# A change to a kernel

A Trainium2 kernel in raw Bass. Each change is traced through the code before it is run; then its result is given, and at the end why.

## The inputs

From the reference program:

~~~python
kernel_name = 'mk_macaron_d1_jaxref_r8_54efab'
_drawn_inputs = setup_inputs
def setup_inputs(seed: int=0):
    np.random.seed(seed)
    _w = jnp.asarray
    def _L0_attn_setup():
        import jax, jax.numpy as jnp
        import numpy as np
        B, S, D, H = (2, 256, 128, 16)
        HD = D // H
        def _rope_cos_sin(seq_len, head_dim, base=10000.0):
            i = jnp.arange(head_dim // 2, dtype=jnp.float32)
            theta = base ** (-2.0 * i / head_dim)
            m = jnp.arange(seq_len, dtype=jnp.float32)
            ang = jnp.outer(m, theta)
            return (jnp.cos(ang), jnp.sin(ang))
        def _apply_rope(x, cos, sin):
            xr = x[..., 0::2]
            xi = x[..., 1::2]
            c = cos[None, :, None, :]
            s = sin[None, :, None, :]
            out_r = xr * c - xi * s
            out_i = xr * s + xi * c
            return jnp.stack([out_r, out_i], axis=-1).reshape(x.shape)
        key = jax.random.key(seed)
        ks = jax.random.split(key, 7)
        sc = 1.0 / np.sqrt(D)
        return {'x': jax.random.normal(ks[0], (B, S, D), dtype=jnp.float32), 'wq_w': jax.random.normal(ks[1], (D, D), dtype=jnp.float32) * sc, 'wq_b': jax.random.normal(ks[2], (D,), dtype=jnp.float32) * 0.01, 'wk_w': jax.random.normal(ks[3], (D, D), dtype=jnp.float32) * sc, 'wk_b': jax.random.normal(ks[4], (D,), dtype=jnp.float32) * 0.01, 'wv_w': jax.random.normal(ks[5], (D, D), dtype=jnp.float32) * sc, 'wv_b': jax.random.normal(ks[6], (D,), dtype=jnp.float32) * 0.01}
    _L0_attn_in = _L0_attn_setup()
    def _L0_ffn_setup():
        import jax, jax.numpy as jnp
        import numpy as np
        key = jax.random.key(seed)
        k1, k2, k3, k4 = jax.random.split(key, 4)
        B, T, M = (4, 256, 128)
        E, F = (16, 512)
        x = jax.random.normal(k1, (B, T, M), dtype=jnp.float32) * 0.02
        Wg = jax.random.normal(k2, (M, E), dtype=jnp.float32) * 0.02
        w1 = jax.random.normal(k3, (E, M, F), dtype=jnp.float32) * 0.02
        w2 = jax.random.normal(k4, (E, F, M), dtype=jnp.float32) * 0.02
        return {'x': x, 'Wg': Wg, 'w1': w1, 'w2': w2}
    _L0_ffn_in = _L0_ffn_setup()
    _d = {'L0_attn_x': _L0_attn_in['x'], 'L0_attn_wq_w': _L0_attn_in['wq_w'], 'L0_attn_wq_b': _L0_attn_in['wq_b'], 'L0_attn_wk_w': _L0_attn_in['wk_w'], 'L0_attn_wk_b': _L0_attn_in['wk_b'], 'L0_attn_wv_w': _L0_attn_in['wv_w'], 'L0_attn_wv_b': _L0_attn_in['wv_b'], 'L0_ffn_Wg': _L0_ffn_in['Wg'], 'L0_ffn_w1': _L0_ffn_in['w1'], 'L0_ffn_w2': _L0_ffn_in['w2']}
    _x0 = _d['L0_attn_x']
    _d['L0_attn_x'] = jax.random.normal(jax.random.fold_in(jax.random.key(seed), 1), (8, 512, 128), dtype=_x0.dtype)
    del _x0
    return _d
def setup_inputs(seed=0):
    import zlib
    import numpy as np
    out = dict(_drawn_inputs(seed))
    spreads = {}
    factors = {'L0_attn_wq_b': 8.0,
     'L0_attn_wk_b': 8.0,
     'L0_attn_wv_b': 5.327,
     'L0_ffn_Wg': 8.0,
     'L0_ffn_w1': 8.0,
     'L0_ffn_w2': 8.0}
    for name, (base, spread) in spreads.items():
        noise = np.random.default_rng([zlib.crc32(name.encode()), seed]).standard_normal(out[name].shape)
        drawn = base * np.exp(spread * noise) if base else spread * noise
        out[name] = jnp.asarray(drawn.astype(out[name].dtype))
    for name, factor in factors.items():
        out[name] = (out[name] * factor).astype(out[name].dtype)
    return out
~~~

## The kernel

This version passes the check below. Parts that the changes do not touch are left out, as marked.

~~~python
from contextlib import ExitStack
import concourse.bass as bass
from concourse import mybir
ALU = mybir.AluOpType
ACT = mybir.ActivationFunctionType
AX = mybir.AxisListType
F32 = mybir.dt.float32
BF16 = mybir.dt.bfloat16
I32 = mybir.dt.int32
U32 = mybir.dt.uint32
P = 128
BATCH, SEQ, D = 8, 512, 128
TOKENS = BATCH * SEQ
TT = SEQ // P
EXPERTS, HID = 16, 512
# ... lines 16 to 19 left out
EPS = 1e-5
NOWHERE = 1 << 20
UNROLL = 4
class Steps:
    def __init__(self, eng, sem, start=0):
        self.eng, self.sem, self.start, self.n = eng, sem, start, 0
    def did(self, instruction):
        instruction.then_inc(self.sem, 1)
        self.n += 1
    def settle(self):
        self.eng.wait_ge(self.sem, self.start + self.n)
ROUTE_STEPS = 15
STAGES = 2
TILES = TOKENS // P
GROUP = 8
GROUPS = TILES // GROUP
TABLE = 2
# ... lines 37 to 47 stand in the diff
ALL_QUADS = BATCH * QUADS
PREPARED = 6
def macaron_block_kernel(nc, x, wq_t, wk_t, wv_t, qk_bias, v_bias, wg, w1, w2, rope, identity, count_mats,
                         expert_iota, token_number, out):
    SCALE = 1.0 / float(HEAD_DIM) ** 0.5
    with ExitStack() as ctx:
        def sb(name, shape, dt):
            return ctx.enter_context(nc.sbuf_tensor(name, shape, dt))
        def sem(name):
            return ctx.enter_context(nc.semaphore(name))
        y_rows = nc.dram_tensor("y_rows", (TOKENS + 1, D), F32).ap()
        slots = nc.dram_tensor("slots", (TOKENS, ROW), F32).ap()
        ident = sb("ident", [P, P], F32)
# ... lines 61 to 74 left out
        minus_half = sb("minus_half", [P, TT], F32)
# ... lines 76 to 80 left out
        first = sb("first", [P, TT], F32)
# ... lines 82 to 105 left out
        weight_of = sb("weight_of", [P, TILES], F32)
# ... lines 107 to 110 left out
        y_row_of = sb("y_row_of", [P, TILES], I32)
# ... lines 112 to 126 left out
        psum = ctx.enter_context(nc.psum_tensor("psum", [P, 8, 512], F32))
        consts_loaded = sem("consts_loaded")
        weights_loaded = sem("weights_loaded")
        w2_loaded = [sem(f"w2_loaded{c}") for c in range(EXPERTS // UNROLL)]
        x_loaded = [sem(f"x_loaded{g}") for g in range(GROUPS)]
        empty_ready = sem("empty_ready")
        slots_cleared = sem("slots_cleared")
        no_row_written = sem("no_row_written")
# ... lines 135 to 154 left out
        weights_ready = sem("weights_ready")
# ... lines 156 to 164 left out
        y_row_ready = sem("y_row_ready")
        slots_gathered = [sem(f"slots_gathered{k}") for k in range(UNROLL)]
        y_written = [sem(f"y_written{k}") for k in range(UNROLL)]
# ... lines 168 to 197 left out
        bias_sb = sb("bias_sb", [P, 4], F32)
        v_bias_sb = sb("v_bias_sb", [P, D], F32)
        rope_sb = sb("rope_sb", [P, 2, SEQ], F32)
        x1_rows = sb("x1_rows", [P, 4, TT, D], F32)
        prep_y = sb("prep_y", [P, 2, TT, D], F32)
        prep_stats = sb("prep_stats", [P, TT, 6], F32)
        prep_moments = sb("prep_moments", [P, TT, 2], F32)
        prep_spread = sb("prep_spread", [P, TT], F32)
        prep_rstd = sb("prep_rstd", [P, TT], F32)
        prep_xn = sb("prep_xn", [P, TT, D], F32)
        prep_xn_t = sb("prep_xn_t", [P, SEQ], F32)
        proj = sb("proj", [P, 4, SEQ], F32)
        turned = sb("turned", [P, 2, SEQ], F32)
        parts = sb("parts", [P, 2, 3, SEQ], BF16)
        v_flat = sb("v_flat", [P, 3, TT, D], F32)
        v_ring = sb("v_ring", [P, QUADS, TT, 4, 32], F32)
        q_ring = sb("q_ring", [P, QUADS, 2, SEQ], BF16)
        k_ring = sb("k_ring", [P, QUADS, 2, SEQ], BF16)
        ident_bf = sb("ident_bf", [P, P], BF16)
        neg_max = sb("neg_max", [P, 2, 2, UNITS], F32)
        shift_rest = sb("shift_rest", [P, 2, UNITS], F32)
        shift_parts = sb("shift_parts", [P, 2, 2, SHIFTS, UNITS], BF16)
        shift_t = sb("shift_t", [2 * SHIFTS * UNITS, P], BF16)
        probs = sb("probs", [P, TT, 4, SEQ], F32)
        out_t = sb("out_t", [P, SEQ], F32)
# ... lines 223 to 225 left out
        x_t = [probs[:, 2, 2 * s:2 * s + 2, :].rearrange("p a c -> p (a c)") for s in range(2)]
        marks = [probs[:, 3, 2 * s:2 * s + 2, :].rearrange("p a c -> p (a c)").bitcast(BF16)
                 .rearrange("p (t c) -> p t c", c=CAP) for s in range(2)]
# ... lines 229 to 234 stand in the diff
        prep_moments_ready = sem("prep_moments_ready")
        prep_rstd_ready = sem("prep_rstd_ready")
        prep_xn_ready = sem("prep_xn_ready")
        v_filled = sem("v_filled")
        ring_cleared = sem("ring_cleared")
        rope_step = sem("rope_step")
        roped = sem("roped")
        first_part_ready = sem("first_part_ready")
        rest_ready = sem("rest_ready")
        second_part_ready = sem("second_part_ready")
        parts_ready = sem("parts_ready")
        parts_written = [sem(f"parts_written{c}") for c in range(2)]
        quad_loaded = [sem(f"quad_loaded{g}") for g in range(QUADS)]
        shift_loaded = sem("shift_loaded")
# ... lines 249 to 253 left out
        shift_kept = sem("shift_kept")
        scores_placed = sem("scores_placed")
        scores_used = sem("scores_used")
        prep_placed = sem("prep_placed")
        prep_kept = sem("prep_kept")
# ... lines 259 to 288 left out
        def invert_group(pool, g):
            pool.wait_ge(all_moments_ready, g + 1)
            nc.gpsimd.tensor_tensor(all_rstd[:, group_tiles(g)], all_spread[:, group_tiles(g)], all_minus_half[:, :],
                                    ALU.pow).then_inc(all_rstd_ready, 1)
# ... lines 293 to 314 left out
        def choose_group(dve, steps, g):
# ... lines 316 to 321 left out
            nc.vector.tensor_tensor(below_of, logits, group_top[:, :].unsqueeze(2).broadcast_to([P, GROUP, EXPERTS]),
                                    ALU.subtract).then_inc(all_below_ready, 1)
# ... lines 324 to 336 left out
        def count_group(pe, g):
            bank, first = 4 + g % 2, GROUP * EXPERTS
# ... lines 339 to 351 left out
        def place_group(dve, steps, g):
# ... lines 353 to 359 left out
            nc.vector.tensor_tensor(carry[:, :], total, carry[:, :], ALU.add).then_inc(carried, 1)
# ... lines 361 to 386 left out
        def weigh_group(dve, g):
            dve.wait_ge(all_exp_ready, g + 1)
            nc.vector.tensor_reduce(group_sum[:, :], group_exp[:, :, :], AX.X, ALU.add).then_inc(sums_read, 1)
# ... lines 390 to 392 left out
            nc.vector.tensor_scalar(weight_of[:, group_tiles(g)], group_sum[:, :], 0.5, None, ALU.mult
                                    ).then_inc(weights_ready, 1)
# ... lines 395 to 404 left out
        def find_y_rows(pool, g):
# ... lines 406 to 410 left out
            nc.gpsimd.tensor_scalar(group_over[:, :], all_loc[:, tiles], float(CAP), float(2 * NO_ROW),
                                    ALU.is_ge, ALU.mult).then_inc(row_step, 1)
            pool.wait_ge(row_step, 4 * g + 2)
            nc.gpsimd.tensor_tensor(group_base[:, :], group_base[:, :], all_loc[:, tiles], ALU.add).then_inc(row_step, 1)
            pool.wait_ge(row_step, 4 * g + 3)
            nc.gpsimd.tensor_tensor(group_base[:, :], group_base[:, :], group_over[:, :], ALU.add).then_inc(row_step, 1)
# ... lines 417 to 641 left out
        def keep_slots_turned(act, n, k):
            act.wait_ge(slot_xn_t_placed, n + 1)
            nc.scalar.copy(slot_xn_t[:, k % 2, :], psum[:, k % 2, 0:CAP]).then_inc(slot_xn_t_ready, 1)
# ... lines 645 to 650 left out
        def scatter_rows(pool, n):
            k = n % UNROLL
            pool.wait_ge(y_used, n + 1)
            for s in range(ST):
                pool.indirect_dma_start(
# ... lines 656 to 658 left out
                    oob_is_err=False).then_inc(rows_written[k], 16)
        def write_y(sp, n):
            k = n % UNROLL
            sp.wait_ge(y_used, n + 1)
            sp.dma_start(y_rows[n * CAP:(n + 1) * CAP, :].rearrange("(s p) c -> p s c", p=P), new_rows[:, k, :, 0:D]
                         ).then_inc(y_written[k], 16)
# ... lines 665 to 689 left out
        def pe_experts(pe, layer):
            first, last = layer * EXPERTS, (layer + 1) * EXPERTS
# ... lines 692 to 698 left out
        def act_experts(act, layer):
            first, last = layer * EXPERTS, (layer + 1) * EXPERTS
# ... lines 701 to 703 left out
            for n in range(first, last):
# ... lines 705 to 710 left out
                if n == 6:
                    act.wait_ge(empty_ready, 4)
                    act.dma_start(y_rows[TOKENS:TOKENS + 1, :], empty[0:1, 0:D]).then_inc(no_row_written, 16)
                    clear_slots(act)
        def dve_experts(dve, layer):
            first, last = layer * EXPERTS, (layer + 1) * EXPERTS
# ... lines 717 to 741 left out
        RING_ORDER = ring_order()
        RING_AT = {item: at for at, item in enumerate(RING_ORDER)}
        def ring_bank(item):
            return 2 + 2 * (RING_AT[item] % 3)
        def wait_ring(pe, item):
            if RING_AT[item] >= 3:
                kind, q, j = RING_ORDER[RING_AT[item] - 3]
                pe.wait_ge(scores_used if kind == "scores" else max_used, q * UNITS + j + 1)
# ... lines 750 to 777 left out
        def bench_done(what):
            kind, n = what[:2]
            if kind == "weighed":
                return o_kept, n + 1
            if kind == "shift":
                return shift_kept, n + 1
            if kind == "sums":
                return attended_ready, n + 1
            if kind == "tokens":
                return xn_t_ready, n + 1
            if kind == "logits":
                return below_ready, n + 1
            if kind == "counts":
                return route_step, route_start(n) + 9
            return prep_kept, n * PREPARED + {"turn": 1, "project": 2 + what[-1], "v": PREPARED}[kind]
        BENCH_ORDER = bench_order()
        BENCH = dict(BENCH_ORDER)
        BENCH |= {("turn", 0): 2, ("v", 0): 7} | {("project", 0, c): 3 + c for c in range(4)}
        def wait_bench(pe, what):
            at = BENCH_ORDER.index((what, BENCH[what])) if (what, BENCH[what]) in BENCH_ORDER else 0
            for earlier, bank in reversed(BENCH_ORDER[:at]):
                if bank == BENCH[what]:
                    pe.wait_ge(*bench_done(earlier))
                    return
        def load_x1(sp, n):
            if n >= 4:
# ... lines 804 to 825 stand in the diff
        def add_first_y(dve, n):
            wait_y(dve, n)
            for t in range(TT):
                i = nc.vector.scalar_tensor_tensor(x1_rows[:, n % 4, t, :], prep_y[:, n % 2, t, :],
# ... lines 830 to 835 stand in the diff
                                    weight_of[:, n * TT:(n + 1) * TT].unsqueeze(2).broadcast_to([P, TT, D]), ALU.mult
                                    ).then_inc(y_weighed, 1)
            pool.wait_ge(y_weighed, n - 1)
            nc.gpsimd.tensor_tensor(x1_rows[:, n % 4, :, :], x1_rows[:, n % 4, :, :], prep_y[:, n % 2, :, :], ALU.add
# ... lines 840 to 865 stand in the diff
            i.then_inc(prep_xn_ready, 1)
        def prep_turn(pe, n):
            pe.wait_ge(prep_xn_ready, n + 1)
            wait_bench(pe, ("turn", n))
            for t in range(TT):
                i = nc.tensor.transpose(psum[:, BENCH["turn", n], t * P:(t + 1) * P], prep_xn[:, t, :], ident[:, :])
            i.then_inc(prep_placed, 1)
        def prep_keep_turned(act, n):
            act.wait_ge(prep_placed, n * PREPARED + 1)
            nc.scalar.copy(prep_xn_t[:, :], psum[:, BENCH["turn", n], :]).then_inc(prep_kept, 1)
        def project(pe, n, c):
            pe.wait_ge(prep_kept, n * PREPARED + 1)
            wait_bench(pe, ("project", n, c))
            w = (wq_sb, wk_sb)[c // 2][:, c % 2, :]
            nc.tensor.matmul(psum[:, BENCH["project", n, c], :], w, prep_xn_t[:, :], start=True, stop=True
                             ).then_inc(prep_placed, 1)
        def keep_projection(act, n, c):
            act.wait_ge(prep_placed, n * PREPARED + 2 + c)
            if n > 0:
                act.wait_ge(roped, (n - 1) * 2 + 1 + c // 2)
            nc.scalar.activation(proj[:, c, :], psum[:, BENCH["project", n, c], :], ACT.Identity,
                                 bias=bias_sb[:, c:c + 1]).then_inc(prep_kept, 1)
        def project_v(pe, n):
            pe.wait_ge(prep_kept, n * PREPARED + 1)
            wait_bench(pe, ("v", n))
            for t in range(TT):
                i = nc.tensor.matmul(psum[:, BENCH["v", n], t * D:(t + 1) * D], prep_xn_t[:, t * P:(t + 1) * P],
                                     wv_sb[:, :], start=True, stop=True)
            i.then_inc(prep_placed, 1)
        def keep_v(act, n):
            act.wait_ge(prep_placed, (n + 1) * PREPARED)
            if n >= 3:
                act.wait_ge(v_filled, (n - 2) * QUADS)
            nc.scalar.copy(v_flat[:, n % 3, :, :], psum[:, BENCH["v", n], :].rearrange("p (t d) -> p t d", t=TT)
                           ).then_inc(prep_kept, 1)
        def rotate(eng, unit, n, c):
            eng.wait_ge(prep_kept, n * PREPARED + 3 + 2 * c)
# ... lines 903 to 952 stand in the diff
            if q >= QUADS:
                pool.wait_ge(o_placed, q - QUADS + 1)
            nc.gpsimd.tensor_tensor(
                v_ring[:, g, :, :, 0:HEAD_DIM],
                v_flat[:, n % 3, :, 32 * g:32 * g + 32].rearrange("p t (h d) -> p t h d", h=4),
                v_bias_sb[:, 32 * g:32 * g + 32].rearrange("p (h d) -> p h d", h=4).unsqueeze(1)
                .broadcast_to([P, TT, 4, HEAD_DIM]), ALU.add).then_inc(v_filled, 1)
        def max_pair(pe, q, j):
            n, g = divmod(q, QUADS)
            pair, tile = divmod(j, TT)
            if j == 0:
                pe.wait_ge(quad_loaded[g], (n + 1) * 64)
            wait_ring(pe, ("max", q, j))
            for par in range(2):
                rows = slice(64 * par, 64 * par + ROWS)
                i = nc.tensor.matmul(psum[:, ring_bank(("max", q, j)) + par, :],
# ... lines 969 to 971 left out
        def take_max(dve, q, j):
# ... lines 973 to 975 left out
            dve.wait_ge(max_placed, q * UNITS + j + 1)
            nc.vector.tensor_reduce(neg_max[:, q % 2, :, j], psum[:, bank:bank + 2, :], AX.X, ALU.max,
                                    negate=True).then_inc(max_used, 1)
        def split_shift(pool, q):
            largest, parts_of = neg_max[:, q % 2, :, :], shift_parts[:, q % 2, :, :, :]
            pool.wait_ge(max_used, (q + 1) * UNITS)
# ... lines 982 to 990 left out
            nc.gpsimd.tensor_tensor(parts_of[:, :, 2, :], shift_rest[:, :, :], parts_of[:, :, 1, :], ALU.subtract
                                    ).then_inc(shift_ready, 1)
        def turn_shift(pe, q):
            pe.wait_ge(shift_ready, q + 1)
            wait_bench(pe, ("shift", q))
            nc.tensor.matmul(psum[0:2 * SHIFTS * UNITS, BENCH["shift", q], 0:P],
                             shift_parts[:, q % 2, :, :, :].rearrange("p a i j -> p (a i j)"), ident_bf[:, :],
                             start=True, stop=True).then_inc(shift_placed, 1)
        def keep_shift(act, q):
            act.wait_ge(shift_placed, q + 1)
# ... lines 1001 to 1012 stand in the diff
            if j == 0:
                pe.wait_ge(shift_loaded, (q + 1) * 32)
            wait_ring(pe, ("scores", q, j))
            for par in range(2):
                rows = slice(64 * par, 64 * par + ROWS + SHIFTS)
                i = nc.tensor.matmul(psum[:, ring_bank(("scores", q, j)) + par, :],
                                     k_ring[rows, g, pair, tile * P:(tile + 1) * P], q_ring[rows, g, pair, :],
                                     start=True, stop=True)
            i.then_inc(scores_placed, 1)
        def exponential(act, q, j):
            tile, pair = divmod(j, 2)
            bank = ring_bank(("scores", q, j))
            act.wait_ge(scores_placed, q * UNITS + j + 1)
            nc.scalar.activation(probs[:, tile, 2 * pair:2 * pair + 2, :], psum[:, bank:bank + 2, :], ACT.Exp, scale=SCALE
                                 ).then_inc(scores_used, 1)
        def weigh(pe, q, tile, half):
# ... lines 1029 to 1031 left out
            if half == 0:
                pe.wait_ge(scores_used, q * UNITS + 2 * tile + 2)
            columns = slice(half * (SEQ // 2), (half + 1) * (SEQ // 2))
# ... lines 1035 to 1040 left out
        def keep_sums(act, q):
            act.wait_ge(o_placed, q + 1)
            nc.scalar.copy(out_t[:, :], psum[:, BENCH["weighed", q], :]).then_inc(o_kept, 1)
# ... lines 1044 to 1050 left out
        def divide(dve, q):
# ... lines 1052 to 1056 left out
            if g == 0 and q > 0:
                dve.wait_ge(x2_ready, q // QUADS)
            nc.vector.tensor_tensor(
                attended[:, :, 32 * g:32 * g + 32].rearrange("p t (h d) -> p t h d", h=4), sums[:, :, :, 0:HEAD_DIM],
                weight[:, :, :].unsqueeze(3).broadcast_to([P, TT, 4, HEAD_DIM]), ALU.mult).then_inc(attended_ready, 1)
        def add_residual(eng, unit, b):
            s = b % 2
            eng.wait_ge(attended_ready, (b + 1) * QUADS)
            if b >= 2:
                eng.wait_ge(dispatched[s], 16 * TT * (b // 2))
            if b > 0:
                eng.wait_ge(x2_passed, b * 16)
# ... lines 1069 to 1074 left out
        def pe_batch(pe, b):
            uses = batch_bench(b)
            for g in range(QUADS):
                q = b * QUADS + g
                for j in range(UNITS):
# ... lines 1080 to 1082 left out
                    if (g, j) in uses:
                        kind, n = uses[g, j][:2]
# ... lines 1085 to 1202 left out
        attention_constants = [(wq_sb[:, :, :], wq_t), (wk_sb[:, :, :], wk_t), (wv_sb[:, :], wv_t),
                               (bias_sb[:, :], qk_bias), (v_bias_sb[:, :], v_bias.broadcast_to([P, D])),
                               (rope_sb[:, :, :], rope)]
        def load_x(sp, g):
            for half in range(2):
                first = (2 * g + half) * SEQ
                tiles = slice(g * GROUP + half * TT, g * GROUP + (half + 1) * TT)
# ... lines 1210 to 1220 left out
        def _(sp):
            for g in range(GROUPS):
# ... lines 1223 to 1225 left out
            for n in range(EXPERTS):
                load_w1(sp, n + UNROLL)
                write_y(sp, n)
                if n == 2:
                    for dst, src in attention_constants:
                        sp.dma_start(dst, src).then_inc(weights_loaded, 16)
# ... lines 1232 to 1244 stand in the diff
                sp.wait_ge(dispatched[s], 16 * TT * (BATCH // STAGES))
            for n in range(EXPERTS, EXPERTS + UNROLL):
                load_slots(sp, n)
# ... lines 1248 to 1253 left out
        def _(pool):
            nc.gpsimd.memset(all_minus_half[:, :], -0.5).then_inc(empty_ready, 1)
            nc.gpsimd.memset(minus_half[:, :], -0.5).then_inc(empty_ready, 1)
# ... lines 1257 to 1268 left out
            for g in range(GROUPS):
                fill_table_rhs(pool, g)
            pool.wait_ge(table_ready, 1)
# ... lines 1272 to 1289 stand in the diff
            scatter_tokens(pool, LAST_ROUTED, LAST_ROUTED % 2)
            pool.wait_ge(x2_passed, 16 * BATCH)
            pool_experts(pool)
        @block.vector
        def _(dve):
# ... lines 1295 to 1299 left out
            steps = Steps(dve, group_step)
            measure_group(dve, 0)
            centre_gate(dve)
            for g in range(0, GROUPS, 2):
# ... lines 1304 to 1308 left out
            nc.vector.memset(carry[:, :], 0.0).then_inc(route_step, 1)
            nc.vector.tensor_copy(ident_bf[:, :], ident[:, :])
            nc.vector.memset(k_ring[:, :, :, :], 1.0).then_inc(ring_cleared, 1)
# ... lines 1312 to 1324 stand in the diff
            attend_all(dve, dve_batch)
            divide(dve, LAST_QUAD)
            add_residual(dve, nc.vector, BATCH - 1)
            dve.wait_ge(x2_ready, BATCH)
            s = (BATCH - 1) % 2
            steps = Steps(dve, route_step, route_start(LAST_ROUTED))
            measure(dve, steps, s)
            choose(dve, steps, LAST_ROUTED, BENCH["logits", BATCH - 1])
            route(dve, steps, LAST_ROUTED, s, BENCH["counts", BATCH - 1], BATCH - 1)
            dve_experts(dve, 1)
        @block.scalar
        def _(act):
            for dst, src in routing_constants:
                act.dma_start(dst, src).then_inc(consts_loaded, 16)
            for g in range(GROUPS):
                keep_group(act, g)
# ... lines 1341 to 1352 stand in the diff
            gate_exponentials(act, LAST_ROUTED)
            act_experts(act, 1)
        @block.tensor
        def _(pe):
# ... lines 1357 to 1371 left out
            add_to_table(pe, 1)
            count_group(pe, 3)
            add_to_table(pe, 2)
# ... lines 1375 to 1390 stand in the diff
            for half in range(2):
                weigh(pe, LAST_QUAD, TT - 1, half)
# ... lines 1393 to 1395 left out
            turn_tokens(pe, LAST_ROUTED, s, BENCH["tokens", BATCH - 1])
            gate_logits(pe, LAST_ROUTED, s, BENCH["logits", BATCH - 1])
            wait_bench(pe, ("counts", BATCH - 1))
            count_places(pe, LAST_ROUTED, BENCH["counts", BATCH - 1])
            pe_experts(pe, 1)
def kernel(L0_attn_x, L0_attn_wq_w, L0_attn_wq_b, L0_attn_wk_w, L0_attn_wk_b, L0_attn_wv_w, L0_attn_wv_b,
# ... lines 1402 to 1406 left out
    quad, par, feat, pair = np.meshgrid(np.arange(QUADS), np.arange(2), np.arange(HEAD_DIM), np.arange(2),
# ... lines 1408 to 1443 left out
~~~

## The check

Each version is built for the chip and then run in the instruction-level simulator with its race detector on. The run must end, and the outputs must be finite and agree with the reference within bounds. A version can fail by a data race, a semaphore race, a deadlock, NaN or inf, wrong values, a read of memory that it has not written, or a refusal by the build. The simulator fills memory that was never written with NaN and refuses most reads of bytes that still belong to an earlier tile. The race detector takes semaphore waits and drains, with what follows from them, as order. Queue order serves between TensorE's matmuls and transposes, except in the row-tile case below; on another engine it does not order a compute instruction's write after an earlier compute instruction's read, whatever the distance. It also counts as data races, when nothing orders them, two engines on one PSUM bank and 32-partition quadrant, reads included; two matmuls from different row tiles of one tiling mode into one bank and quadrant; and two Pool instructions in which different Q7 cores both read or both write the same 16 partitions, the cores being counted from each operand's start partition. A wait on an engine's compute instruction covers its earlier compute instructions. Most reads of SBUF or PSUM bytes last written under another tensor's name are refused, padding included.

## Change 1, to the kernel above

~~~diff
--- before.py
+++ after.py
@@ -37,11 +37,12 @@
 NO_ROW = TOKENS
 HEADS, HEAD_DIM = 16, 8
 QUADS = HEADS // 4
-Q_PARTS = (0, 0, 0, 1, 1, 2)
-K_PARTS = (0, 1, 2, 0, 1, 0)
+Q_PARTS = (0, 0, 0, 1, 2, 1)
+K_PARTS = (1, 2, 0, 0, 0, 1)
 SLOTS = len(Q_PARTS)
-PART_SLOTS = (((0, 2, 1, 0), (3, 4, 1, 1), (5, 5, 1, 2)),
-              ((0, 3, 3, 0), (5, 5, 1, 0), (1, 4, 3, 1), (2, 2, 1, 2)))
+PARTS = 3
+PART_SLOTS = (((0, 2, 1), (3, 5, 2), (4, 4, 1)),
+              ((2, 4, 1), (0, 5, 5), (1, 1, 1)))
 ROWS = SLOTS * HEAD_DIM
 SHIFTS = 3
 UNITS = 8
@@ -229,6 +230,12 @@
         qk_rows = nc.dram_tensor("qk_rows", (BATCH, 2, SLOTS, P, SEQ), BF16).ap()
         x1_loaded = [sem(f"x1_loaded{s}") for s in range(4)]
         y_gathered = [sem(f"y_gathered{s}") for s in range(2)]
+        half_gathered = [sem(f"half_gathered{h}") for h in range(2)]
+        half_step = sem("half_step")
+        half_moments_ready = sem("half_moments_ready")
+        half_rstd_ready = sem("half_rstd_ready")
+        half_xn_ready = sem("half_xn_ready")
+        half_placed = sem("half_placed")
         x1_ready = sem("x1_ready")
         y_weighed = sem("y_weighed")
         prep_stats_ready = sem("prep_stats_ready")
@@ -804,22 +811,26 @@
                 sp.wait_ge(x2_ready, n - 3)
             sp.dma_start(x1_rows[:, n % 4, :, :], x[n * SEQ:(n + 1) * SEQ, :].rearrange("(t p) d -> p t d", p=P)
                          ).then_inc(x1_loaded[n % 4], 16)
+        def gather_y_tile(pool, n, t, gathered):
+            pool.indirect_dma_start(
+                out=prep_y[:, n % 2, t, :], out_offset=None, in_=y_rows[:, :],
+                in_offset=bass.IndirectOffsetOnAxis(ap=y_row_of[:, n * TT + t:n * TT + t + 1].bitcast(U32), axis=0),
+                bounds_check=TOKENS, oob_is_err=False).then_inc(gathered, 16)
         def gather_y(pool, n):
-            if n == 0:
-                pool.wait_ge(no_row_written, 16)
-                pool.wait_ge(y_row_ready, GROUPS)
-                for k in range(UNROLL):
-                    pool.wait_ge(y_written[k], 16 * (EXPERTS // UNROLL))
             if n >= 2:
                 pool.wait_ge(x1_ready, n - 1)
             for t in range(TT):
-                pool.indirect_dma_start(
-                    out=prep_y[:, n % 2, t, :], out_offset=None, in_=y_rows[:, :],
-                    in_offset=bass.IndirectOffsetOnAxis(ap=y_row_of[:, n * TT + t:n * TT + t + 1].bitcast(U32), axis=0),
-                    bounds_check=TOKENS, oob_is_err=False).then_inc(y_gathered[n % 2], 16)
+                gather_y_tile(pool, n, t, y_gathered[n % 2])
+        def gather_first_y(pool):
+            pool.wait_ge(no_row_written, 16)
+            pool.wait_ge(y_row_ready, GROUPS)
+            for k in range(UNROLL):
+                pool.wait_ge(y_written[k], 16 * (EXPERTS // UNROLL))
+            for t in range(TT):
+                gather_y_tile(pool, 0, t, half_gathered[t // 2])
         def wait_y(eng, n):
             eng.wait_ge(x1_loaded[n % 4], 16 * (n // 4 + 1))
-            eng.wait_ge(y_gathered[n % 2], 16 * TT * (n // 2 + 1))
+            eng.wait_ge(y_gathered[n % 2], 16 * TT * (n // 2 + n % 2))
             eng.wait_ge(weights_ready, GROUPS)
             if n > 0:
                 eng.wait_ge(x1_ready, n)
@@ -830,6 +841,58 @@
                                                    weight_of[:, n * TT + t:n * TT + t + 1], x1_rows[:, n % 4, t, :],
                                                    ALU.mult, ALU.add)
             i.then_inc(x1_ready, 1)
+        def add_half(dve, h):
+            if h == 0:
+                dve.wait_ge(x1_loaded[0], 16)
+                dve.wait_ge(weights_ready, GROUPS)
+            dve.wait_ge(half_gathered[h], 16 * 2)
+            for t in (2 * h, 2 * h + 1):
+                i = nc.vector.scalar_tensor_tensor(x1_rows[:, 0, t, :], prep_y[:, 0, t, :], weight_of[:, t:t + 1],
+                                                   x1_rows[:, 0, t, :], ALU.mult, ALU.add)
+            return i
+        def measure_half(dve, steps, h):
+            tiles = (2 * h, 2 * h + 1)
+            for t in tiles:
+                i = nc.vector.bn_stats(prep_stats[:, t, :], x1_rows[:, 0, t, :])
+            steps.did(i)
+            steps.settle()
+            for t in tiles:
+                i = nc.vector.bn_aggr(prep_moments[:, t, :], prep_stats[:, t, :])
+            steps.did(i)
+            steps.settle()
+            nc.vector.tensor_scalar(prep_spread[:, 2 * h:2 * h + 2], prep_moments[:, 2 * h:2 * h + 2, 1], EPS, None,
+                                    ALU.add).then_inc(half_moments_ready, 1)
+        def invert_half(pool, h):
+            pool.wait_ge(half_moments_ready, h + 1)
+            nc.gpsimd.tensor_tensor(prep_rstd[:, 2 * h:2 * h + 2], prep_spread[:, 2 * h:2 * h + 2],
+                                    minus_half[:, 0:2], ALU.pow).then_inc(half_rstd_ready, 1)
+        def normalize_half(dve, h):
+            dve.wait_ge(half_rstd_ready, h + 1)
+            for t in (2 * h, 2 * h + 1):
+                i = nc.vector.tensor_scalar(prep_xn[:, t, :], x1_rows[:, 0, t, :], prep_moments[:, t, 0:1],
+                                            prep_rstd[:, t:t + 1], ALU.subtract, ALU.mult)
+            return i
+        def turn_half(pe, h):
+            pe.wait_ge(half_xn_ready, h + 1)
+            for t in (2 * h, 2 * h + 1):
+                i = nc.tensor.transpose(psum[:, BENCH["turn", 0], t * P:(t + 1) * P], prep_xn[:, t, :], ident[:, :])
+            return i
+        def keep_half_turned(act, h):
+            columns = slice(2 * h * P, 2 * (h + 1) * P)
+            if h == 0:
+                act.wait_ge(half_placed, 1)
+            else:
+                act.wait_ge(prep_placed, 1)
+            return nc.scalar.copy(prep_xn_t[:, columns], psum[:, BENCH["turn", 0], columns])
+        def rotate_placed(dve, c, side):
+            at = 2 * c + side
+            dve.wait_ge(prep_placed, 2 + at)
+            nc.vector.scalar_tensor_tensor(proj[:, at, :], psum[:, BENCH["project", 0, at], :], bias_sb[:, at:at + 1],
+                                           rope_sb[:, side, :], ALU.add, ALU.mult).then_inc(prep_kept, 1)
+        def add_rotated(dve, c):
+            dve.wait_ge(prep_kept, 3 + 2 * c)
+            nc.vector.tensor_tensor(turned[:, c, :], proj[:, 2 * c, :], proj[:, 2 * c + 1, :], ALU.add
+                                    ).then_inc(roped, 1)
         def add_y(pool, n):
             wait_y(pool, n)
             nc.gpsimd.tensor_tensor(prep_y[:, n % 2, :, :], prep_y[:, n % 2, :, :],
@@ -840,26 +903,24 @@
                                     ).then_inc(x1_ready, 1)
         def prep_measure(dve, n):
             dve.wait_ge(x1_ready, n + 1)
-            if n > 0:
-                dve.wait_ge(prep_xn_ready, n)
+            dve.wait_ge(prep_xn_ready, n)
             for t in range(TT):
                 i = nc.vector.bn_stats(prep_stats[:, t, :], x1_rows[:, n % 4, t, :])
             i.then_inc(prep_stats_ready, 1)
-            dve.wait_ge(prep_stats_ready, n * 2 + 1)
+            dve.wait_ge(prep_stats_ready, n * 2 - 1)
             for t in range(TT):
                 i = nc.vector.bn_aggr(prep_moments[:, t, :], prep_stats[:, t, :])
             i.then_inc(prep_stats_ready, 1)
-            dve.wait_ge(prep_stats_ready, n * 2 + 2)
+            dve.wait_ge(prep_stats_ready, n * 2)
             nc.vector.tensor_scalar(prep_spread[:, :], prep_moments[:, :, 1], EPS, None, ALU.add
                                     ).then_inc(prep_moments_ready, 1)
         def prep_invert(pool, n):
-            pool.wait_ge(prep_moments_ready, n + 1)
+            pool.wait_ge(prep_moments_ready, n)
             nc.gpsimd.tensor_tensor(prep_rstd[:, :], prep_spread[:, :], minus_half[:, :], ALU.pow
                                     ).then_inc(prep_rstd_ready, 1)
         def prep_normalize(eng, unit, n):
-            eng.wait_ge(prep_rstd_ready, n + 1)
-            if n > 0:
-                eng.wait_ge(prep_placed, (n - 1) * PREPARED + 1)
+            eng.wait_ge(prep_rstd_ready, n)
+            eng.wait_ge(prep_placed, (n - 1) * PREPARED + 1)
             for t in range(TT):
                 i = unit.tensor_scalar(prep_xn[:, t, :], x1_rows[:, n % 4, t, :], prep_moments[:, t, 0:1],
                                        prep_rstd[:, t:t + 1], ALU.subtract, ALU.mult)
@@ -903,50 +964,54 @@
             unit.tensor_tensor(proj[:, 2 * c, :], proj[:, 2 * c, :], rope_sb[:, 0, :], ALU.mult)
             unit.tensor_tensor(proj[:, 2 * c + 1, :], proj[:, 2 * c + 1, :], rope_sb[:, 1, :], ALU.mult
                                     ).then_inc(rope_step, 1)
-            eng.wait_ge(rope_step, n * 2 + (c + 1))
+            eng.wait_ge(rope_step, (n - 1) * 2 + (c + 1))
             unit.tensor_tensor(turned[:, c, :], proj[:, 2 * c, :], proj[:, 2 * c + 1, :], ALU.add
                                     ).then_inc(roped, 1)
-        def keep_first_part(eng, unit, n, c):
+        def keep_first_part(eng, copy, n, c):
             eng.wait_ge(roped, n * 2 + (c + 1))
             if n > 0:
-                eng.wait_ge(parts_written[c], n * (16 * len(PART_SLOTS[c])))
-            unit.tensor_copy(parts[:, c, 0, :], turned[:, c, :]).then_inc(first_part_ready, 1)
+                eng.wait_ge(parts_written[c], n * 16 * PARTS)
+            copy(parts[:, c, 0, :], turned[:, c, :]).then_inc(first_part_ready, 1)
         def take_rest(eng, unit, n, c):
             eng.wait_ge(first_part_ready, n * 2 + (c + 1))
             unit.tensor_tensor(turned[:, c, :], turned[:, c, :], parts[:, c, 0, :], ALU.subtract
                                     ).then_inc(rest_ready, 1)
-        def keep_second_part(eng, unit, n, c):
+        def keep_second_part(eng, copy, n, c):
             eng.wait_ge(rest_ready, n * 2 + (c + 1))
-            unit.tensor_copy(parts[:, c, 1, :], turned[:, c, :]).then_inc(second_part_ready, 1)
+            copy(parts[:, c, 1, :], turned[:, c, :]).then_inc(second_part_ready, 1)
         def keep_third_part(eng, unit, n, c):
             eng.wait_ge(second_part_ready, n * 2 + (c + 1))
             unit.tensor_tensor(parts[:, c, 2, :], turned[:, c, :], parts[:, c, 1, :], ALU.subtract
                                     ).then_inc(parts_ready, 1)
         def split(eng, unit, n, c):
-            keep_first_part(eng, unit, n, c)
+            keep_first_part(eng, unit.tensor_copy, n, c)
             take_rest(eng, unit, n, c)
-            keep_second_part(eng, unit, n, c)
+            keep_second_part(eng, unit.tensor_copy, n, c)
             keep_third_part(eng, unit, n, c)
-        def write_parts(sp, n, c):
-            sp.wait_ge(parts_ready, n * 2 + (c + 1))
-            for first, last, step, part in PART_SLOTS[c]:
-                count = (last - first) // step + 1
-                sp.dma_start(qk_rows[n, c, first:last + 1:step, :, :].rearrange("s f t -> f s t"),
-                             parts[:, c, part, :].unsqueeze(1).broadcast_to([P, count, SEQ])
-                             ).then_inc(parts_written[c], 16)
+        def write_part(eng, n, c, part):
+            eng.wait_ge((first_part_ready, second_part_ready, parts_ready)[part], n * 2 + (c + 1))
+            first, last, step = PART_SLOTS[c][part]
+            count = (last - first) // step + 1
+            eng.dma_start(qk_rows[n, c, first:last + 1:step, :, :].rearrange("s f t -> f s t"),
+                          parts[:, c, part, :].unsqueeze(1).broadcast_to([P, count, SEQ])
+                          ).then_inc(parts_written[c], 16)
+        def write_parts(eng, n, c):
+            for part in range(PARTS):
+                write_part(eng, n, c, part)
+        def load_side(eng, q, c):
+            n, g = divmod(q, QUADS)
+            eng.wait_ge(parts_written[c], (n + 1) * 16 * PARTS)
+            if q >= QUADS:
+                eng.wait_ge(scores_placed, (q - QUADS + 1) * UNITS)
+            for par in range(2):
+                ring = (q_ring, k_ring)[c][64 * par:64 * par + ROWS, g, :, :]
+                features = slice(16 * (2 * g + par), 16 * (2 * g + par + 1))
+                eng.dma_start(ring.rearrange("p h s -> p (h s)"),
+                              qk_rows[n, c, :, features, :].rearrange("s (d h) t -> s d (h t)", h=2)
+                              ).then_inc(quad_loaded[g], 16)
         def load_quad(sp, q):
-            n, g = divmod(q, QUADS)
             for c in range(2):
-                sp.wait_ge(parts_written[c], (n + 1) * (16 * len(PART_SLOTS[c])))
-            if q >= QUADS:
-                sp.wait_ge(scores_placed, (q - QUADS + 1) * UNITS)
-            for c in range(2):
-                for par in range(2):
-                    ring = (q_ring, k_ring)[c][64 * par:64 * par + ROWS, g, :, :]
-                    features = slice(16 * (2 * g + par), 16 * (2 * g + par + 1))
-                    sp.dma_start(ring.rearrange("p h s -> p (h s)"),
-                                 qk_rows[n, c, :, features, :].rearrange("s (d h) t -> s d (h t)", h=2)
-                                 ).then_inc(quad_loaded[g], 16)
+                load_side(sp, q, c)
         def fill_v(pool, q):
             n, g = divmod(q, QUADS)
             pool.wait_ge(prep_kept, (n + 1) * PREPARED)
@@ -1001,12 +1066,14 @@
             if q > 0:
                 act.wait_ge(shift_loaded, q * 32)
             nc.scalar.copy(shift_t[:, :], psum[0:2 * SHIFTS * UNITS, BENCH["shift", q], 0:P]).then_inc(shift_kept, 1)
+        def load_shift_side(eng, q, par):
+            eng.wait_ge(shift_kept, q + 1)
+            first = 64 * par + ROWS
+            eng.dma_start(q_ring[first:first + SHIFTS, q % QUADS, :, :],
+                          shift_t[par * SHIFTS * UNITS:(par + 1) * SHIFTS * UNITS, :]).then_inc(shift_loaded, 16)
         def load_shift(sp, q):
-            sp.wait_ge(shift_kept, q + 1)
             for par in range(2):
-                first = 64 * par + ROWS
-                sp.dma_start(q_ring[first:first + SHIFTS, q % QUADS, :, :],
-                             shift_t[par * SHIFTS * UNITS:(par + 1) * SHIFTS * UNITS, :]).then_inc(shift_loaded, 16)
+                load_shift_side(sp, q, par)
         def score_pair(pe, q, j):
             g = q % QUADS
             tile, pair = divmod(j, 2)
@@ -1232,13 +1299,13 @@
                 if n in (4, 6, 8):
                     load_x1(sp, n // 2 - 2)
             sp.wait_ge(ring_cleared, 2)
-            for c in range(2):
-                write_parts(sp, 0, c)
-            for q in range(3):
+            write_parts(sp, 0, 0)
+            load_side(sp, 0, 0)
+            for q in (1, 2):
                 load_quad(sp, q)
-            for c in range(2):
-                write_parts(sp, 1, c)
-            load_shift(sp, 0)
+            load_shift_side(sp, 0, 0)
+            write_parts(sp, 1, 0)
+            write_parts(sp, 1, 1)
             attend_all(sp, sp_batch)
             pass_x2(sp, BATCH - 1)
             for s in range(STAGES):
@@ -1272,18 +1339,23 @@
             pool_first_experts(pool)
             pool.wait_ge(slots_cleared, 16)
             pool.wait_ge(weights_loaded, 16 * len(attention_constants))
-            for n in range(2):
-                gather_y(pool, n)
-                prep_invert(pool, n)
+            gather_first_y(pool)
+            for h in range(2):
+                invert_half(pool, h)
+            gather_y(pool, 1)
+            prep_invert(pool, 1)
             gather_y(pool, 2)
-            pool.wait_ge(parts_ready, 2)
-            for c in range(2):
-                rotate(pool, nc.gpsimd, 1, c)
-                split(pool, nc.gpsimd, 1, c)
-            add_y(pool, 2)
             for q in range(QUADS):
                 fill_v(pool, q)
+            rotate(pool, nc.gpsimd, 1, 0)
+            keep_first_part(pool, nc.gpsimd.tensor_copy, 1, 0)
+            take_rest(pool, nc.gpsimd, 1, 0)
             split_shift(pool, 0)
+            keep_second_part(pool, nc.gpsimd.tensor_copy, 1, 0)
+            keep_third_part(pool, nc.gpsimd, 1, 0)
+            rotate(pool, nc.gpsimd, 1, 1)
+            split(pool, nc.gpsimd, 1, 1)
+            add_y(pool, 2)
             attend_all(pool, pool_batch)
             invert_deviation(pool, LAST_ROUTED, LAST_ROUTED % 2)
             scale_logits(pool, LAST_ROUTED, LAST_ROUTED % 2)
@@ -1312,13 +1384,27 @@
             nc.vector.memset(v_ring[:, :, :, :, HEAD_DIM:HEAD_DIM + 1], 1.0)
             nc.vector.memset(v_ring[:, :, :, :, HEAD_DIM + 1:], 0.0).then_inc(ring_cleared, 1)
             dve_experts(dve, 0)
-            for n in range(2):
-                add_first_y(dve, n)
-                prep_measure(dve, n)
-                prep_normalize(dve, nc.vector, n)
-            for c in range(2):
-                rotate(dve, nc.vector, 0, c)
-                split(dve, nc.vector, 0, c)
+            steps = Steps(dve, half_step)
+            for h in range(2):
+                i = add_half(dve, h)
+                steps.did(i)
+                steps.settle()
+                measure_half(dve, steps, h)
+            normalize_half(dve, 0).then_inc(half_xn_ready, 1)
+            normalize_half(dve, 1).then_inc(half_xn_ready, 1)
+            dve.wait_ge(weights_loaded, 16 * len(attention_constants))
+            rotate_placed(dve, 0, 0)
+            rotate_placed(dve, 0, 1)
+            add_rotated(dve, 0)
+            rotate_placed(dve, 1, 0)
+            take_rest(dve, nc.vector, 0, 0)
+            rotate_placed(dve, 1, 1)
+            keep_third_part(dve, nc.vector, 0, 0)
+            add_rotated(dve, 1)
+            split(dve, nc.vector, 0, 1)
+            add_first_y(dve, 1)
+            prep_measure(dve, 1)
+            prep_normalize(dve, nc.vector, 1)
             for q in range(2):
                 for j in range(UNITS):
                     take_max(dve, q, j)
@@ -1341,12 +1427,20 @@
                 load_w2(act, g)
             act_experts(act, 0)
             act.wait_ge(weights_loaded, 16 * len(attention_constants))
-            for n in range(2):
-                prep_keep_turned(act, n)
-                for c in range(4):
-                    keep_projection(act, n, c)
-                keep_v(act, n)
+            keep_half_turned(act, 0)
+            keep_half_turned(act, 1).then_inc(prep_kept, 1)
+            keep_first_part(act, nc.scalar.copy, 0, 0)
+            keep_second_part(act, nc.scalar.copy, 0, 0)
+            keep_v(act, 0)
+            act.wait_ge(ring_cleared, 2)
+            write_parts(act, 0, 1)
+            load_side(act, 0, 1)
+            prep_keep_turned(act, 1)
+            for c in range(4):
+                keep_projection(act, 1, c)
+            keep_v(act, 1)
             keep_shift(act, 0)
+            load_shift_side(act, 0, 1)
             attend_all(act, act_batch)
             keep_sums(act, LAST_QUAD)
             keep_turned(act, LAST_ROUTED, (BATCH - 1) % 2, BENCH["tokens", BATCH - 1])
@@ -1375,16 +1469,21 @@
             add_to_table(pe, 3)
             pe_experts(pe, 0)
             pe.wait_ge(weights_loaded, 16 * len(attention_constants))
-            for n in range(2):
-                prep_turn(pe, n)
-                for c in range(4):
-                    project(pe, n, c)
-                project_v(pe, n)
+            turn_half(pe, 0).then_inc(half_placed, 1)
+            turn_half(pe, 1).then_inc(prep_placed, 1)
+            for c in range(4):
+                project(pe, 0, c)
+            project_v(pe, 0)
             pe.wait_ge(ring_cleared, 2)
             pe.wait_ge(prep_kept, PREPARED)
+            prep_turn(pe, 1)
             for q in range(2):
                 for j in range(UNITS):
                     max_pair(pe, q, j)
+                    if (q, j) in ((0, 2), (0, 3), (0, 4), (0, 5)):
+                        project(pe, 1, j - 2)
+                    if (q, j) == (0, 6):
+                        project_v(pe, 1)
                     if (q, j) == (1, 1):
                         turn_shift(pe, 0)
             attend_all(pe, pe_batch)
~~~

### Trace

**Step 1. Inventory, in diff order.**
- Constants: `Q_PARTS`, `K_PARTS` and `PART_SLOTS` are reordered, and `PARTS = 3` is new.
- Semaphores: `half_gathered[0..1]`, `half_step`, `half_moments_ready`, `half_rstd_ready`, `half_xn_ready` and `half_placed` are added.
- Gathers: batch 0 moves to `gather_first_y` on `half_gathered`; the `wait_y` count becomes `n // 2 + n % 2`.
- New batch 0 helpers touch `x1_rows[:,0]`, `prep_y[:,0]`, `prep_stats`, `prep_moments`, `prep_spread`, `prep_rstd`, `prep_xn`, `prep_xn_t`, PSUM banks 2 to 6, `proj` and `turned`.
- `prep_measure`, `prep_invert` and `prep_normalize` are rebased for n >= 1.
- `rotate` is rebased; the splits take a `copy` argument; DMA writes and loads are split per part and per side.
- `load_shift` is split per `par`.
- SP, Pool, DVE, ACT and PE streams are reordered for batches 0 and 1.

**Step 2. Part tables.** The old (q, k) pairs are 00, 01, 02, 10, 11, 20. The new ones, slot by slot, are 01, 02, 00, 10, 20, 11, which is the same set. For Q, part 0 fills slots 0, 1, 2; part 1 fills 3 and 5 (step 2); part 2 fills 4. For K, part 0 fills 2, 3, 4; part 1 fills 0 and 5; part 2 fills 1. All six slots on each side are written once, with the part that the tuples name. Three DMAs per side give 48, which `16 * PARTS` matches.

**Step 3. Gather counts.** Batch 0 puts two tiles on each `half_gathered[h]`, so 32 each, and `add_half` waits for `16 * 2`. For `wait_y`, n=1 needs 64 on `y_gathered[1]`, n=2 needs 64 on `y_gathered[0]`, n=3 needs 128 on `y_gathered[1]`, and n=6 needs 192 on `y_gathered[0]` from batches 2, 4, 6. The counts agree.

**Step 4. Half chain on DVE.** `half_step` rises to 1 (add), 2 (stats) and 3 (aggr) for h=0, then to 4, 5, 6, each followed by `settle()`. The spread write increments `half_moments_ready`, and `invert_half` waits h+1. Its write goes to `half_rstd_ready`, and `normalize_half` waits on that. The halves use disjoint columns. `x1_rows` is read by `bn_stats` only after the settled add. The data path inside batch 0 is ordered.

**Step 5. Rebased statistics counters.** For n=1, `bn_stats` gives `prep_stats_ready` 1, waited as `n * 2 - 1` = 1; `bn_aggr` gives 2, waited as 2. `prep_moments_ready` and `prep_rstd_ready` become 1 and are waited as n=1. These four places were lowered by one batch, because batch 0 no longer increments those semaphores.

**Step 6. Are `x1_ready` and `prep_xn_ready` treated the same way?** The increments of `x1_ready` in printed code are `i.then_inc(x1_ready, 1)` in `add_first_y` and the one in `add_y`. Batch 0 used to call `add_first_y(dve, 0)`. It now runs:

`i = add_half(dve, h)` / `steps.did(i)`

`Steps.did` does `instruction.then_inc(self.sem, 1)` with `self.sem` = `half_step`. `add_half` has no `then_inc` of its own, so batch 0 leaves `x1_ready` at 0.

The waits kept batch numbering. DVE next calls `add_first_y(dve, 1)`, which calls `wait_y(dve, 1)`, holding `if n > 0: eng.wait_ge(x1_ready, n)`, that is `x1_ready >= 1`. The only producer of that first increment on DVE is the instruction behind this same wait. On Pool, `gather_y(pool, 2)` runs `if n >= 2: pool.wait_ge(x1_ready, n - 1)`, again `>= 1`, and the Pool increment in `add_y(pool, 2)` stands later in the same stream, behind this wait.

Both streams stop with `x1_ready` at 0. Could a left-out line raise it? In the passing version `prep_measure(dve, 0)` used `x1_ready >= 1` to order the batch 0 add before `bn_stats`, so an increment from the earlier expert code would have defeated that order; the printed producers start with batch 0.

**Step 7. `prep_xn_ready`.** `normalize_half` is followed both times by `.then_inc(half_xn_ready, 1)`. `prep_measure(dve, 1)` waits `prep_xn_ready >= 1`, but the first increment is in `prep_normalize(..., 1)`, behind it. `prep_turn(pe, 1)` waits `n + 1` = 2. This is a second independent self-block on DVE, in the same shape as step 6.

**Step 8. `prep_kept` from two engines.** Batch 0 increments come from ACT (`keep_half_turned`, `keep_v`) and DVE (four `rotate_placed`). `add_rotated(dve, 0)` waits for 3: ACT issues `keep_v` only after `keep_first_part`, which needs `roped >= 1`, so the turn and two rotates are the only possible sources. `add_rotated(dve, 1)` waits for 5. By then ACT may have passed `keep_second_part` (`rest_ready >= 1`) and `keep_v` (`prep_placed >= 6`), neither tied to `rotate_placed(dve, 1, 1)`. The five can be turn, three rotates and `keep_v`, with the write of `proj[:, 3, :]` still unfinished. The Trainium skill's VectorE page says the DRAIN does not make a same-engine read after write safe. The usual timing favours the rotate: it starts as soon as `take_rest` is out, while ACT has a copy to do before `keep_v`. So this is a possible semaphore race, dependent on how alternatives are examined.

**Step 9. Removed Pool wait `parts_ready, 2`.** `rotate(pool, 1, 0)` waits `prep_kept >= 9`, which needs ACT's batch 1 projections. ACT issues those after `write_parts(act, 0, 1)`, whose last wait is `parts_ready >= 2`. The ordering of `roped`, `first_part_ready` and the rest is inherited from there.

**Step 10. Split DMAs.** `quad_loaded[0]` still totals 64 from SP and ACT together. `shift_loaded` totals 32 for q=0, and `keep_shift(act, 1)` waits for 32 before `shift_kept` reaches 2, so q=1 cannot lend increments to q=0.

**Step 11. New operands.** `rotate_placed` reads one PSUM bank, an SBUF pointer scalar and `rope_sb`, and writes SBUF fp32. It has only one PSUM tensor input, and DVE waits for `weights_loaded` before the constants are used. `minus_half[:, 0:2]` matches the two-column operand.

**Step 12. Weighing.** The stop at `x1_ready >= 1` is met on every schedule: DVE cannot enter batch 1 and Pool cannot issue the gather for batch 2, so scores and second experts never run. The `prep_xn_ready` wait would stop it again. The count of 5 in step 8 stands earlier in DVE's stream but was judged only a possible semaphore race there, so it is ranked below the stop. The forecast is that the simulator ends with DVE and Pool waiting forever.

Verdict before the run: it deadlocks (chance of passing: 3 in 100).

### Result

The version failed with a data race.

~~~text
PsumBankConflict: PSUM bank conflict (core 0): PE WRITE(psum) and the earlier Activation READ(psum) both use PSUM bank 2, partitions 0-31, and nothing orders them: the earlier instruction is Activation instruction #69 and engine PE is only synchronized with Activation instructions through #68.
Prior Instruction I-4063 : ACT TensorCopy wait:S[half_placed]>=1 out=[dt.float32@prep_xn_t_set:[[512, 128], [1, 256]]] in=[dt.float32@psum_set+1024:[[4096, 128], [1, 256]]] 
Current Instruction I-5533 :  PE Matmult wait:S[half_xn_ready]>=2 out=[dt.float32@psum_set+1280:[[4096, 128], [1, 128]]] in=[dt.float32@ident_set:[[128, 128], [1, 128]], dt.float32@prep_xn_set+256:[[512, 128], [1, 128]]] start_tensor_calc=True stop_tensor_calc=True is_transpose=True tile_size=(128, 128) tile_position=(0, 0) 
~~~

## Trying a fix

PE's I-5533 is the first transpose of `turn_half(pe, 1)`, into bank 2 at column 256; Activation's #69, I-4063, is `keep_half_turned(act, 0)`, reading columns 0 to 255 there. PE waits only for `half_xn_ready >= 2`, which DVE raises without ACT, so PE is synchronized through #68 only. Disjoint columns still share a bank. The change set this off by splitting one turn into two around the copy. ACT's half 0 copy must release the bank to PE; reusing `half_placed` needs no new semaphore or bank. The same missing handoffs exist in steps 6, 7 and 8: batch 0 never raises `x1_ready` or `prep_xn_ready`, and `keep_v` can supply the fifth `prep_kept` count before `rotate_placed(dve, 1, 1)` finishes. These are mended too.

~~~diff
--- before.py
+++ after.py
@@ -874,5 +874,9 @@
             return i
         def turn_half(pe, h):
-            pe.wait_ge(half_xn_ready, h + 1)
+            if h == 0:
+                pe.wait_ge(half_xn_ready, 1)
+            else:
+                pe.wait_ge(prep_xn_ready, 1)
+                pe.wait_ge(half_placed, 2)
             for t in (2 * h, 2 * h + 1):
                 i = nc.tensor.transpose(psum[:, BENCH["turn", 0], t * P:(t + 1) * P], prep_xn[:, t, :], ident[:, :])
@@ -1388,9 +1392,13 @@
             for h in range(2):
                 i = add_half(dve, h)
-                steps.did(i)
-                steps.settle()
+                if h == 0:
+                    steps.did(i)
+                    steps.settle()
+                else:
+                    i.then_inc(x1_ready, 1)
+                    dve.wait_ge(x1_ready, 1)
                 measure_half(dve, steps, h)
             normalize_half(dve, 0).then_inc(half_xn_ready, 1)
-            normalize_half(dve, 1).then_inc(half_xn_ready, 1)
+            normalize_half(dve, 1).then_inc(prep_xn_ready, 1)
             dve.wait_ge(weights_loaded, 16 * len(attention_constants))
             rotate_placed(dve, 0, 0)
@@ -1428,8 +1436,9 @@
             act_experts(act, 0)
             act.wait_ge(weights_loaded, 16 * len(attention_constants))
-            keep_half_turned(act, 0)
+            keep_half_turned(act, 0).then_inc(half_placed, 1)
             keep_half_turned(act, 1).then_inc(prep_kept, 1)
             keep_first_part(act, nc.scalar.copy, 0, 0)
             keep_second_part(act, nc.scalar.copy, 0, 0)
+            act.wait_ge(roped, 2)
             keep_v(act, 0)
             act.wait_ge(ring_cleared, 2)
~~~

PE's second half now waits until ACT has finished reading bank 2. The final half add and normalize give `x1_ready` and `prep_xn_ready` their first counts, while `Steps` still counts its own increments. `keep_v` follows `roped >= 2`, so the wait for five sees the turn and four rotates. None of these waits forms a printed cycle. The remaining risk is a fault in left-out batch code or in the reordered bench uses; a pass is more likely. Chance of passing: 80 in 100.

The patched version passed the check.

The passing run confirms the patched handshakes together; no hunk was tested alone, and the patched version was not run on a chip. Waiting for `half_placed` 2 cures the bank conflict. It gives up the overlap of PE's second-half transposes with ACT's first-half copy; placing the halves in separate banks would keep it. Waiting for `roped` 2 also holds back `keep_v`; a separate semaphore for the rotates would avoid that.

## Why change 1 failed

The deciding rule is in the check and in the Trainium skill's PSUM page: two engines whose accesses to one bank and quadrant overlap in time collide whatever the columns, and the check reports such a pair when nothing orders it. The page measured `PSUM_COLLISION` with wrong data for readers, so a chip run whose accesses overlap is harmed. In the original kernel `prep_turn` placed all four transposes before its single `prep_placed` increment, and ACT copied only after that.

The trace in hindsight. Step 4 went wrong by omission. It ended on "The data path inside batch 0 is ordered" after following only DVE and Pool. No step followed `turn_half` and `keep_half_turned`, although step 1 had listed banks 2 to 6. Disjoint halves were checked for the SBUF columns, while the bank rule was never applied to `psum[:, BENCH["turn", 0], ...]`. Setting `pe.wait_ge(half_xn_ready, h + 1)` beside `act.wait_ge(half_placed, 1)` would have shown that PE never waits for ACT between the halves.

Step 12 forecast a run that ends with DVE and Pool waiting forever, and the run ended with the bank conflict instead. The conflict comes earlier in the streams than the batch 1 waits. Steps 6 and 7 still hold by the printed code, though no run showed the stop. Step 8's mixed count of 5 on `prep_kept` is sound as a possibility that no run showed; the patched version excludes it by holding `keep_v` behind `roped` 2.

To carry over. When one produce-then-copy step through PSUM is cut into halves with their own signals, check whether the second half's write waits for the first half's reader on another engine. Disjoint columns of one bank and quadrant do not separate them.
